# A change to a kernel

A Trainium2 kernel in Tile for eight cores. Each change is traced through the code before it is run; then its result is given, and at the end why.

## The inputs

From the reference program:

~~~python
kernel_name = 'mk_cond_seq_d2_seqx_r4_797be2'
~~~

The reference program's inputs, by name, type and shape, before any split over the cores:

~~~text
x: bfloat16 [8, 256, 256]
cond_256: bfloat16 [8, 64]
fside_BxS_0: bfloat16 [8, 256]
L0_cond_Wd: bfloat16 [128, 256]
L0_cond_bd: bfloat16 [128]
L0_cond_Wu: bfloat16 [256, 128]
L0_cond_bu: bfloat16 [256]
L0_cond_Wdd: bfloat16 [32768, 64]
L0_cond_bdd: bfloat16 [32768]
L0_cond_Wdu: bfloat16 [32768, 64]
L0_cond_bdu: bfloat16 [32768]
L1_cond_W_t1: bfloat16 [256, 64]
L1_cond_b_t1: bfloat16 [256]
L1_cond_W_t2: bfloat16 [256, 256]
L1_cond_b_t2: bfloat16 [256]
L1_cond_W_c: bfloat16 [1536, 256]
L1_cond_b_c: bfloat16 [1536]
L1_cond_W_qkv: bfloat16 [768, 256]
L1_cond_b_qkv: bfloat16 [768]
L1_cond_W_o: bfloat16 [256, 256]
L1_cond_b_o: bfloat16 [256]
L1_cond_W_f1: bfloat16 [1024, 256]
L1_cond_b_f1: bfloat16 [1024]
L1_cond_W_f2: bfloat16 [256, 1024]
L1_cond_b_f2: bfloat16 [256]
~~~

## The kernel

This version passes the check below.

~~~python
from contextlib import ExitStack
import concourse.bass as bass
import concourse.tile as tile
from concourse import mybir
from concourse.libnrt import (
    CoreAddress,
    get_dma_mask_from_physical,
    logical_to_physical_core_id,
)
from concourse.masks import make_identity
BF = mybir.dt.bfloat16
F32 = mybir.dt.float32
ACT = mybir.ActivationFunctionType
ALU = mybir.AluOpType
AX = mybir.AxisListType
ALL8 = ("core_a", "core_b", "hbm")
def input_shard_spec():
    return {
        "x": (ALL8, None, None),
        "fside_BxS_0": (ALL8, None),
        "L0_cond_Wdd": (ALL8, None),
        "L0_cond_Wdu": (ALL8, None),
        "L1_cond_W_f1": (ALL8, None),
        "L1_cond_W_f2": (None, ALL8),
    }
def kernel(tc, ins, outs):
    with tc.sbuf_pool(name="sb", bufs=1) as sb, tc.psum_pool(name="ps", bufs=1) as ps, ExitStack() as stack:
        _body(tc, ins, outs, sb, ps, stack)
def _body(tc, ins, outs, sb, ps, stack):
    nc = tc.nc
    out = outs[0]
    W = {k.split("cond_", 1)[1]: v for k, v in ins.items() if k.startswith("L")}
    x, cond, fside = ins["x"], ins["cond_256"], ins["fside_BxS_0"]
    def T(shape, name, dtype=BF):
        return sb.tile(shape, dtype, name=name)
    def bank(tag, bufs, name, dtype):
        return ps.tile([128, 512 if dtype == F32 else 1024], dtype, name=name, tag=tag, bufs=bufs)
    def gen(name, dtype=F32):
        return bank("g", 7, name, dtype)
    st = sb_ = gen
    recv = T([64, 1024], "recv")
    gout = T([128, 2, 7, 256], "gout")
    rw = T([128, 8, 512], "rw")
    cc = stack.enter_context(
        tc.collective(replica_groups=[list(range(8))], shared_outs=[recv[:], gout[:], rw[:]], sems=4))
    stack.enter_context(tc.manual_schedule(engines={mybir.EngineType.PE, mybir.EngineType.DVE,
                                                    mybir.EngineType.Activation, mybir.EngineType.SP,
                                                    mybir.EngineType.Pool}))
    pid = nc.gpsimd.partition_id()
    vec, act, pe, pool, sync = nc.vector, nc.scalar, nc.tensor, nc.gpsimd, nc.sync
    act.preload_act_table_set("natural_log_exp_and_others")
    cdup = T([8, 2, 64], "cdup")
    hw = T([128, 2, 32, 64], "hw")
    BA = T([128, 128], "BA")
    BT = T([128, 128], "BT")
    VB = T([128, 256], "VB")
    zer = T([128, 512], "zer")
    hblk = T([128, 32], "hblk")
    ident = T([128, 128], "ident")
    ident01 = T([128, 128], "ident01")
    identf = T([128, 128], "identf", F32)
    ones = T([128, 128], "ones")
    wqT = T([128, 2, 2, 4, 128], "wqT")
    mpad = T([128, 2, 4, 128], "mpad")
    vaug = T([128, 2, 16, 17], "vaug")
    epst = T([128, 1], "epst", F32)
    cblk = T([128, 2], "cblk")
    make_identity(nc, ident[:])
    vec.memset(zer[:], 0.0)
    vec.memset(BA[:], 0.0)
    vec.memset(hblk[:], 0.0)
    vec.memset(BT[:], 0.0)
    vec.memset(BT[0:4, :].rearrange("p (g e) -> p g e", e=32)[:, :, 16:17], 1.0)
    vec.memset(VB[:], 0.0)
    vec.memset(ones[:], 1.0)
    vec.memset(epst[:], 1e-5)
    vec.memset(cblk[:], 0.0)
    vec.memset(wqT[:], 0.0)
    vec.memset(mpad[:], 0.0)
    vec.memset(vaug[:], 1.0)
    def rows(v, n):
        return v.flatten().rearrange("(r c) -> r c", r=n)
    def nat(name, src, c):
        t = T([128, c, src.shape[1]], name)
        return t, dict(out=t[:], in_=src[:, :].rearrange("(c p) h -> p c h", p=128))
    wsrc = [W["Wdd"][:, :].rearrange("(p s) h -> p s h", s=32),
            W["Wdu"][:, :].rearrange("(p s) h -> p s h", s=32)]
    for sh in range(2):
        for m in range(2):
            eng = sync if m == 0 else act
            eng.dma_start(out=hw[:, m, sh * 16:sh * 16 + 16, :], in_=wsrc[m][:, sh * 16:sh * 16 + 16, :])
    sync.dma_start(out=cdup[:], in_=cond[:, :].unsqueeze(1).to_broadcast([8, 2, 64]))
    wt1, d = nat("wt1", W["W_t1"], 2)
    sync.dma_start(**d)
    wt2, d = nat("wt2", W["W_t2"], 2)
    sync.dma_start(**d)
    xn = T([128, 2, 256], "xn")
    act.dma_start(out=xn[:], in_=x[0].rearrange("(c p) d -> p c d", p=128))
    pool.dma_start(out=BA[32:33, :].rearrange("p (k h) -> p k h", k=2),
                   in_=cond[bass.ds(pid, 1), :].unsqueeze(1).to_broadcast([1, 2, 64]))
    RB = {}
    r0 = 0
    for nm, src, n in [("b_t1", W["b_t1"][:], 2), ("b_t2", W["b_t2"][:], 2), ("fs", fside[:, :], 2),
                       ("b_c", W["b_c"][:], 12), ("bd", W["bd"][:], 1)]:
        RB[nm] = r0
        pool.dma_start(out=BA[r0:r0 + n, :], in_=rows(src, n))
        r0 += n
    for k, nm in enumerate(("b_o", "b_f2")):
        pool.dma_start(out=BT[72 + 2 * k:74 + 2 * k, :], in_=rows(W[nm][:], 2))
    pool.dma_start(out=BT[64:72, :], in_=rows(W["b_f1"][:], 8))
    wc = T([128, 12, 256], "wc")
    wc_src = W["W_c"][:, :].rearrange("(c p) h -> p c h", p=128)
    wbase = T([64, 1024], "wbase")
    bbase = T([64, 1024], "bbase")
    def base_dma(dst, a, b):
        for m, nm in enumerate([a, b]):
            src = W[nm][:, :].flatten() if nm[0] == "W" else W[nm][:]
            sync.dma_start(out=dst[m:64:2, :], in_=src.rearrange("(q f) -> q f", f=1024))
    base_dma(wbase, "Wd", "Wu")
    base_dma(bbase, "bdd", "bdu")
    sync.dma_start(out=wc[:, 0:6, :], in_=wc_src[:, 0:6, :])
    sync.dma_start(out=VB[0:1, :], in_=rows(W["bu"][:], 1))
    resid = ps.tile([128, 2, 256], F32, name="resid", tag="resid", bufs=1)
    def warm(dst, n):
        for _ in range(n):
            pe.matmul(dst, lhsT=zer[:, 0:128], rhs=zer[:, 0:dst.shape[-1]], start=True, stop=True,
                      skip_group_check=True)
    warm(resid[:].rearrange("p a b -> p (a b)"), 7)
    WT = T([128, 32, 128], "WT")
    hsb = T([128, 32, 32], "hsb")
    def hwt(s0, n, eng, alloc):
        p = alloc(f"phw{s0}", BF)
        for i in range(n):
            for m in range(2):
                pe.transpose(p[64 * m:64 * m + 64, i * 128:(i + 1) * 128], hw[:, m, s0 + i, :], ident[:],
                             tile_position=(0, 64 * m))
        eng(out=WT[:, s0:s0 + n, :].rearrange("p s c -> p (s c)"), in_=p[:, 0:n * 128])
    def hyper(sh):
        p = sb_(f"phs{sh}")
        for j in range(4):
            rhs = WT[:, sh * 16:sh * 16 + 16, j * 32:j * 32 + 32].rearrange("k s c -> k c s")
            pe.matmul(p[32 * j:32 * j + 32, :], lhsT=hblk[:], rhs=rhs, start=True, stop=True,
                      tile_position=(0, 32 * j))
        return act.activation(out=hsb[:, :, sh * 16:sh * 16 + 16], in_=p[:].rearrange("p (c s) -> p c s", s=16),
                              func=ACT.Copy, scale=0.1)
    hwt(0, 8, vec.tensor_copy, st)
    hwt(8, 8, act.copy, st)
    pcb = gen("pcb", BF)
    pe.transpose(pcb[:, 0:8], cdup[:].rearrange("b k h -> b (k h)"), ident[0:8, 0:8])
    vec.tensor_copy(out=hblk[0:64, 0:32:4], in_=pcb[0:64, 0:8])
    vec.tensor_copy(out=hblk[64:128, 2:32:4], in_=pcb[64:128, 0:8])
    vec.tensor_scalar(out=ident01[:], in0=ident[:], scalar1=0.1, scalar2=None, op0=ALU.mult)
    hwt(16, 8, vec.tensor_copy, st)
    hwt(24, 4, act.copy, gen)
    hwt(28, 4, vec.tensor_copy, st)
    hyper(0)
    pxt = st("pxt", BF)
    for dc in range(2):
        for lt in range(2):
            pe.transpose(pxt[:, dc * 256 + lt * 128: dc * 256 + lt * 128 + 128],
                         xn[:, lt, dc * 128:(dc + 1) * 128], ident[:])
    for h in range(2):
        p = gen(f"phs1{h}")
        for j in range(4):
            rhs = WT[:, 16:32, j * 32 + 16 * h:j * 32 + 16 * h + 16].rearrange("k s c -> k c s")
            pe.matmul(p[32 * j:32 * j + 32, 0:256], lhsT=hblk[:], rhs=rhs, start=True, stop=True,
                      tile_position=(0, 32 * j))
        o_, i_ = hsb[:, 16 * h:16 * h + 16, 16:32], p[:, 0:256].rearrange("p (c s) -> p c s", s=16)
        if h == 0:
            vec.tensor_scalar(out=o_, in0=i_, scalar1=0.1, scalar2=None, op0=ALU.mult)
        else:
            last_h = act.activation(out=o_, in_=i_, func=ACT.Copy, scale=0.1)
    pt2 = st("pt2", BF)
    for kc in range(2):
        for oc in range(2):
            c = (kc * 2 + oc) * 128
            pe.transpose(pt2[:, c:c + 128], wt2[:, oc, kc * 128:(kc + 1) * 128], ident[:])
    pbt = gen("pbt", BF)
    pe.transpose(pbt[:, 0:128], wt1[:].rearrange("p c h -> p (c h)"), ident[:])
    wt1T = T([128, 128], "wt1T")
    vec.tensor_copy(out=wt1T[:], in_=pbt[:, 0:128])
    inc = cc.remote_dma_broadcast_einops(
        recv[:], hsb[:].rearrange("p c s -> p (c s)")[0:128:2, :],
        remote_sem=cc.sems[0], rearrange="R (j S m) f -> S (R j m) f", sizes={"j": 4, "m": 2})
    cc.wait_inc(cc.sems[0], inc, acquire=[recv[:]])
    gated = sync.dma_start(out=wc[:, 6:12, :], in_=wc_src[:, 6:12, :])
    tc.add_manual_dep(gated.ins, last_h.ins.name,
                      mybir.DependencyInfo(mybir.DependencyClass.Sync, mybir.DependencyReason.DATA),
                      reason="weights behind the exchange")
    wf1, d = nat("wf1", W["W_f1"], 1)
    sync.dma_start(**d)
    wf2, d = nat("wf2", W["W_f2"], 2)
    sync.dma_start(**d)
    wqkv, d = nat("wqkv", W["W_qkv"], 6)
    sync.dma_start(**d)
    sync.dma_start(out=BT[0:4, :].rearrange("s (g e) -> s g e", e=32)[:, :, 0:16],
                   in_=W["b_qkv"][0:256].rearrange("(s g d) -> s g d", s=4, d=16))
    sync.dma_start(out=BT[76:78, :], in_=rows(W["b_qkv"][512:768], 2))
    wo, d = nat("wo", W["W_o"], 2)
    sync.dma_start(**d)
    bcol = T([128, 32], "bcol", F32)
    def bc(nm, n):
        return bcol[:, RB[nm]:RB[nm] + n]
    pba = gen("pba", BF)
    pe.transpose(pba[:, 0:128], BA[:], ident[:])
    vec.tensor_copy(out=cblk[0:64, 0:1], in_=pba[0:64, 32:33])
    vec.tensor_copy(out=cblk[64:128, 1:2], in_=pba[64:128, 32:33])
    vec.tensor_copy(out=bcol[:], in_=pba[:, 0:32])
    wt2T = T([128, 2, 256], "wt2T")
    act.copy(out=wt2T[:].rearrange("p a b -> p (a b)"), in_=pt2[:, 0:512])
    pz = gen("pz")
    pe.matmul(pz[:, 0:2], lhsT=wt1T[:], rhs=cblk[:], start=True, stop=True)
    z = T([128, 2], "z", F32)
    u = T([128, 2], "u")
    vec.tensor_tensor(out=z[:], in0=pz[:, 0:2], in1=bc("b_t1", 2), op=ALU.add)
    def silu2(zt, ut, nm):
        th = T([128, 2], "th" + nm, F32)
        act.activation(out=th[:], in_=zt[:], func=ACT.Exp, scale=-1.0)
        vec.tensor_scalar(out=th[:], in0=th[:], scalar1=1.0, scalar2=None, op0=ALU.add)
        vec.reciprocal(out=th[:], in_=th[:])
        vec.tensor_tensor(out=ut[:], in0=th[:], in1=zt[:], op=ALU.mult)
    wcT = T([128, 2, 12, 128], "wcT")
    def wct(kc, c0, cn, eng):
        p = st(f"pwc{kc}{c0}", BF)
        for c in range(cn):
            pe.transpose(p[:, c * 128:(c + 1) * 128], wc[:, c0 + c, kc * 128:(kc + 1) * 128], ident[:])
        eng(out=wcT[:, kc, c0:c0 + cn, :].rearrange("p a b -> p (a b)"), in_=p[:, 0:cn * 128])
    bfs = T([128, 2], "bfs", F32)
    vec.tensor_tensor(out=bfs[:], in0=bc("b_t2", 2), in1=bc("fs", 2), op=ALU.add)
    silu2(z, u, "1")
    xT = T([128, 2, 256], "xT")
    vec.tensor_copy(out=xT[:].rearrange("p a b -> p (a b)"), in_=pxt[:, 0:512])
    pe.matmul(resid[:].rearrange("p a b -> p (a b)"), lhsT=ident[:], rhs=xn[:].rearrange("p a b -> p (a b)"),
              start=True, stop=False, skip_group_check=True)
    pl0 = [gen("pl00"), gen("pl01")]
    def l0w(src, idt, first, last):
        for c in range(8):
            n, h = divmod(c, 2)
            pe.matmul(pl0[h][:, n * 64:(n + 1) * 64], lhsT=src[:, c * 128:(c + 1) * 128], rhs=idt[0:64, 0:64],
                      start=(first and n == 0), stop=(last and n == 3), skip_group_check=True)
    l0w(wbase, ident, True, False)
    l0w(bbase, ident01, False, False)
    wct(0, 0, 6, vec.tensor_copy)
    pt = gen("pt")
    for oc in range(2):
        for kc in range(2):
            pe.matmul(pt[:, oc:oc + 1], lhsT=wt2T[:, kc, oc * 128:(oc + 1) * 128], rhs=u[:, kc:kc + 1],
                      start=(kc == 0), stop=(kc == 1))
    z2 = T([128, 2], "z2", F32)
    u2 = T([128, 2], "u2")
    vec.tensor_tensor(out=z2[:], in0=pt[:, 0:2], in1=bfs[:], op=ALU.add)
    silu2(z2, u2, "2")
    ccol = T([128, 12], "ccol", F32)
    wvT = T([128, 2, 256], "wvT")
    pqw = {}
    def wqkvt(kc):
        pq = st(f"pq{kc}", BF)
        for c in range(4):
            pe.transpose(pq[:, c * 128:(c + 1) * 128], wqkv[:, c, kc * 128:(kc + 1) * 128], ident[:])
        pqw[kc] = pq
    def wqe(kc, i):
        act.copy(out=wqT[:, i, kc, :, :].rearrange("p s (g e) -> p (s g) e", e=32)[:, :, 0:16],
                 in_=pqw[kc][:, i * 256:(i + 1) * 256].rearrange("p (g d) -> p g d", d=16))
    def wvt():
        p = gen("pqv", BF)
        for kc in range(2):
            for c in range(2):
                o = (kc * 2 + c) * 128
                pe.transpose(p[:, o:o + 128], wqkv[:, 4 + c, kc * 128:(kc + 1) * 128], ident[:])
        act.copy(out=wvT[:].rearrange("p a b -> p (a b)"), in_=p[:, 0:512])
    l0w(recv, ident, False, True)
    wct(1, 0, 6, act.copy)
    wdT = T([128, 2, 32, 4], "wdT")
    wuT = T([128, 32, 8], "wuT")
    for h, cp in ((0, vec.tensor_copy), (1, act.copy)):
        v = pl0[h][:, 0:256].rearrange("p (n q m) -> p q n m", n=4, q=32)
        cp(out=wdT[:, h, :, :], in_=v[:, :, :, 0])
        cp(out=wuT[:].rearrange("p q (n h) -> p h q n", h=2)[:, h, :, :], in_=v[:, :, :, 1])
    wct(0, 6, 6, vec.tensor_copy)
    for lt in range(2):
        pe.matmul(resid[:, lt, :], lhsT=ones[:], rhs=VB[:], start=False, stop=False, skip_group_check=True)
    pd = [gen("pd0"), gen("pd1")]
    dT = T([128, 256], "dT")
    for lt in range(2):
        l_ = slice(lt * 128, (lt + 1) * 128)
        for dh in range(2):
            pe.matmul(pd[lt][:, 0:128], lhsT=wdT[:, dh, :, :].rearrange("p q n -> p (q n)"), rhs=xT[:, dh, l_],
                      start=(dh == 0), stop=(dh == 1))
        if lt == 0:
            act.activation(out=dT[:, l_], in_=pd[lt][:, 0:128], func=ACT.Relu, bias=bc("bd", 1))
        else:
            vec.tensor_scalar(out=dT[:, l_], in0=pd[lt][:, 0:128], scalar1=bc("bd", 1), scalar2=0.0, op0=ALU.add,
                              op1=ALU.max)
    wct(1, 6, 6, act.copy)
    for lt in range(2):
        pe.matmul(resid[:, lt, :], lhsT=dT[:, lt * 128:(lt + 1) * 128], rhs=wuT[:].rearrange("p q c -> p (q c)"),
                  start=False, stop=False, skip_group_check=True)
    abias = T([128, 4], "abias", F32)
    diag = T([128, 8, 128], "diag")
    def mkdiag(eng, i):
        v = abias[:, i:i + 1] if i < 4 else ccol[:, 4 + i:5 + i]
        eng.tensor_scalar(out=diag[:, i, :], in0=ident[:], scalar1=v, scalar2=None, op0=ALU.mult)
    class LN:
        def __init__(self, nm, gc, bcl, per_lt=False):
            self.per_lt = per_lt
            self.nm, self.gc, self.bcl = nm, gc, bcl
            self.pT = None
            self.src = [resid[:, 0, :], resid[:, 1, :]]
            self.hT = T([128, 2, 256], "hT" + nm)
            self.hn = T([128, 2, 256], "hn" + nm)
            self.st = T([128, 2, 6], "st" + nm, F32)
            self.mv = T([128, 2, 2], "mv" + nm, F32)
            self.rs = T([128, 2], "rs" + nm, F32)
        def stats(self, lt):
            vec.bn_stats(out=self.st[:, lt, :], in_=self.src[lt])
            vec.bn_aggr(out=self.mv[:, lt, :], in_=self.st[:, lt, :])
        def rstd(self, lt):
            r = self.rs[:, lt:lt + 1]
            act.activation(out=r, in_=self.mv[:, lt, 1:2], func=ACT.Ln, bias=epst[:])
            act.activation(out=r, in_=r, func=ACT.Exp, scale=-0.5)
        def apply(self, lt):
            vec.tensor_scalar(out=self.hn[:, lt, :], in0=self.src[lt], scalar1=self.mv[:, lt, 0:1],
                              scalar2=self.rs[:, lt:lt + 1], op0=ALU.subtract, op1=ALU.mult)
        def trans(self, lt):
            if self.pT is None or (self.per_lt and lt == 1):
                self.pT = (self.pT or []) + [gen(f"pT{self.nm}{lt}{d}", BF) for d in range(1 if self.per_lt else 2)]
            for d in range(2):
                pe.transpose(self.slot(lt, d), self.hn[:, lt, d * 128:(d + 1) * 128], ident[:])
        def slot(self, lt, d):
            b, o = (lt, d) if self.per_lt else (d, lt)
            return self.pT[b][:, o * 128:(o + 1) * 128]
        def evac(self, lt, engs):
            for d in range(2):
                g = ccol[:, self.gc + d:self.gc + d + 1]
                b = ccol[:, self.bcl + d:self.bcl + d + 1]
                o_, i_ = self.hT[:, d, lt * 128:(lt + 1) * 128], self.slot(lt, d)
                if engs[d] is act:
                    act.activation(out=o_, in_=i_, func=ACT.Identity, scale=g, bias=b)
                else:
                    vec.tensor_scalar(out=o_, in0=i_, scalar1=g, scalar2=b, op0=ALU.mult, op1=ALU.add)
    wqkvt(0)
    wqkvt(1)
    pfw = st("pfw", BF)
    for kc in range(2):
        pe.transpose(pfw[:, kc * 128:(kc + 1) * 128], wf1[:, 0, kc * 128:(kc + 1) * 128], ident[:])
    for oc in range(2):
        pe.transpose(pfw[:, 256 + oc * 128:384 + oc * 128], wf2[:, oc, :], ident[:])
    pc = gen("pc")
    for c in range(12):
        for kc in range(2):
            pe.matmul(pc[:, c:c + 1], lhsT=wcT[:, kc, c, :], rhs=u2[:, kc:kc + 1], start=(kc == 0), stop=(kc == 1))
    ln1 = LN("a", 0, 2)
    ln1.stats(0)
    ln1.stats(1)
    ln1.rstd(0)
    ln1.rstd(1)
    fw = T([128, 512], "fw")
    vec.tensor_copy(out=fw[:], in_=pfw[:, 0:512])
    inc = cc.remote_dma_broadcast_einops(rw[:], fw[:], remote_sem=cc.sems[3], repeat="R p f -> S p R f")
    cc.wait_inc(cc.sems[3], inc, acquire=[rw[:]])
    wf2T = T([128, 8, 256], "wf2T")
    woT = T([128, 2, 256], "woT")
    def wot(p):
        for kc in range(2):
            for oc in range(2):
                c = (kc * 2 + oc) * 128
                pe.matmul(p[:, c:c + 128], lhsT=wo[:, oc, kc * 128:(kc + 1) * 128], rhs=diag[:, 4 + oc, :],
                          start=True, stop=True)
        vec.tensor_copy(out=woT[:].rearrange("p a b -> p (a b)"), in_=p[:])
    pbb = gen("pbb", BF)
    pe.transpose(pbb[:, 0:128], BT[:], ident[:])
    ln1.apply(0)
    vec.tensor_tensor(out=ccol[:], in0=pc[:, 0:12], in1=bc("b_c", 12), op=ALU.add)
    for i in (6, 7):
        mkdiag(pool, i)
    ln1.trans(0)
    ln1.apply(1)
    wqe(0, 0)
    wqe(1, 0)
    ln1.evac(0, (act, vec))
    wqe(0, 1)
    bvc = T([128, 2], "bvc")
    bqk = T([128, 4], "bqk", F32)
    vec.tensor_copy(out=bqk[:], in_=pbb[:, 0:4])
    p0 = [gen("pqk00"), gen("pqk01")]
    warm(p0[0][:], 1)
    ln1.trans(1)
    a2b = T([128, 256], "a2b")
    pa2 = gen("pa2")
    pe.matmul(pa2[:, 0:256], lhsT=ones[:], rhs=diag[:, 6:8, :].rearrange("p a b -> p (a b)"), start=True, stop=True)
    ln1.evac(1, (act, vec))
    wqe(1, 1)
    x1s = T([128, 256], "x1s", F32)
    vec.tensor_copy(out=x1s[:], in_=resid[:, 1, :])
    act.copy(out=a2b[:], in_=pa2[:, 0:256])
    vec.tensor_copy(out=bvc[:], in_=pbb[:, 76:78])
    vec.tensor_tensor(out=abias[:], in0=ccol[:, 8:12], in1=pbb[:, 72:76], op=ALU.mult)
    for i in (4, 5, 2, 3):
        mkdiag(pool, i)
    for k in range(4):
        pool.tensor_tensor(out=wf2T[:, 2 * k:2 * k + 2, :], in0=rw[:, 2 * k:2 * k + 2, 256:512],
                           in1=a2b[:].unsqueeze(1).to_broadcast([128, 2, 256]), op=ALU.mult)
    pool.tensor_copy(out=identf[:], in_=ident[:])
    hT = ln1.hT
    qk = T([128, 4, 2, 256], "qk")
    qA = T([128, 4, 256], "qA")
    osb = T([128, 2, 256], "osb")
    E = {}
    pqk = {}
    def proj(s, parts=(0, 1)):
        b = bqk[:, s:s + 1]
        def one(p, i, a=0, b=256):
            for kc in range(2):
                pe.matmul(p[:, i * 256 + a:i * 256 + b], lhsT=wqT[:, i, kc, s, :], rhs=hT[:, kc, a:b],
                          start=(kc == 0), stop=(kc == 1))
        if s == 0:
            for lt in range(2):
                for i in range(2):
                    one(p0[i], i, lt * 128, lt * 128 + 128)
            for i in range(2):
                o_, i_ = qk[:, s, i, :], p0[i][:, i * 256:(i + 1) * 256]
                if i == 0:
                    act.activation(out=o_, in_=i_, func=ACT.Identity, bias=b)
                else:
                    vec.tensor_scalar(out=o_, in0=i_, scalar1=b, scalar2=None, op0=ALU.add)
        else:
            if 0 in parts:
                pqk[s] = gen(f"pqk{s}")
            for i in parts:
                one(pqk[s], i)
    def qke(s, eng=None):
        if eng is vec:
            vec.tensor_scalar(out=qk[:, s, :, :].rearrange("p a b -> p (a b)"), in0=pqk[s][:],
                              scalar1=bqk[:, s:s + 1], scalar2=None, op0=ALU.add)
            return
        act.activation(out=qk[:, s, :, :].rearrange("p a b -> p (a b)"), in_=pqk[s][:], func=ACT.Identity,
                       bias=bqk[:, s:s + 1])
    def smax(s, g, n=0):
        p = sb_(f"pS{s}{g}")
        if n:
            warm(p[:], n)
        for qt in range(2):
            pe.matmul(p[:, qt * 256:(qt + 1) * 256], lhsT=qk[32 * g:32 * g + 32, s, 0, qt * 128:(qt + 1) * 128],
                      rhs=qk[32 * g:32 * g + 32, s, 1, :], start=True, stop=True, tile_position=(32 * g, 0))
        vec.tensor_reduce(out=mpad[:, :, s, 32 * g + 16:32 * g + 17].rearrange("p a b -> p (a b)"),
                          in_=p[:].rearrange("p (a b) -> p a b", b=256), axis=AX.X, op=ALU.max, negate=True)
    pvt = []
    def vproj():
        p = gen("pv")
        for lt in range(2):
            o_ = p[:, lt * 256:(lt + 1) * 256]
            for kc in range(2):
                pe.matmul(o_, lhsT=hT[:, kc, lt * 128:(lt + 1) * 128], rhs=wvT[:, kc, :], start=(kc == 0),
                          stop=(kc == 1))
        pvt.append(p)
    def vev():
        act.copy(out=vaug[:, :, :, 0:16], in_=pvt[0][:].rearrange("p (l h d) -> p l h d", l=2, d=16))
    pqa = {}
    def qaug(s, lo=0, hi=128, n=0, ev=True):
        p = gen(f"pqa{s}{lo}")
        if n:
            warm(p[:, 256:512], n)
        pos = None if hi - lo == 128 else (0, lo)
        pe.matmul(p[lo:hi, 0:256], lhsT=ident[:, lo:hi], rhs=qk[:, s, 0, :], start=True, stop=False,
                  skip_group_check=True, tile_position=pos)
        for qt in range(2):
            pe.matmul(p[lo:hi, qt * 128:(qt + 1) * 128], lhsT=mpad[:, qt, s, lo:hi], rhs=ident[:], start=False,
                      stop=(qt == 1), skip_group_check=True, tile_position=pos)
        pqa[s, lo] = p
        if ev:
            qae(s, lo, hi)
    def qae(s, lo=0, hi=128, cp=act.copy):
        cp(out=qA[lo:hi, s, :], in_=pqa[s, lo][lo:hi, 0:256])
    pst = {}
    def expo(s, g, n=0, ev=True):
        p = st(f"pst{s}{g}")
        if n:
            warm(p[:], n)
        for kt in range(2):
            pe.matmul(p[:, kt * 256:(kt + 1) * 256], lhsT=qk[32 * g:32 * g + 32, s, 1, kt * 128:(kt + 1) * 128],
                      rhs=qA[32 * g:32 * g + 32, s, :], start=True, stop=True, tile_position=(32 * g, 0))
        pst[s, g] = p
        if ev:
            ee(s, g)
    def ee(s, g):
        p = pst[s, g]
        e = T([128, 2, 256], f"E{s}{g}")
        act.activation(out=e[:].rearrange("p a b -> p (a b)"), in_=p[:], func=ACT.Exp, scale=0.25)
        E[s, g] = e
    def av(s, n=0, ev=True, gs=(0, 1, 2, 3)):
        if 0 in gs:
            p = gen(f"po{s}")
            if n:
                warm(p[:], n)
            pav[s] = p[:, 0:256].rearrange("p (a b c) -> p a b c", a=2, b=4)
        po = pav[s]
        for g in gs:
            for qt in range(2):
                for kt in range(2):
                    pe.matmul(po[:, qt, g, 0:17], lhsT=E[s, g][:, kt, qt * 128:(qt + 1) * 128],
                              rhs=vaug[:, kt, s * 4 + g, :], start=(kt == 0), stop=(kt == 1))
        if ev:
            ave(s)
    pav = {}
    def ave(s):
        po = pav[s]
        rc = T([128, 2, 4, 1], f"rc{s}", F32)
        vec.reciprocal(out=rc[:], in_=po[:, :, :, 16:17])
        vec.tensor_tensor(
            out=osb[:, :, s * 64:(s + 1) * 64].rearrange("p q (h d) -> p q h d", d=16),
            in0=po[:, :, :, 0:16], in1=rc[:].to_broadcast([128, 2, 4, 16]), op=ALU.mult)
    proj(0)
    wvt()
    smax(0, 0)
    smax(0, 1)
    proj(1)
    qke(1)
    smax(0, 2)
    smax(0, 3)
    qaug(0, 0, 64)
    smax(1, 0)
    smax(1, 1)
    proj(2, (0,))
    expo(0, 0)
    proj(2, (1,))
    qke(2)
    smax(1, 2)
    smax(1, 3)
    qaug(0, 64, 128)
    expo(0, 1)
    expo(0, 2)
    expo(0, 3, ev=False)
    smax(2, 0)
    smax(2, 1)
    qaug(1)
    ee(0, 3)
    proj(3)
    qke(3, vec)
    expo(1, 0)
    expo(1, 1)
    smax(2, 2)
    smax(2, 3)
    vproj()
    expo(1, 2, 1)
    expo(1, 3, 1, ev=False)
    smax(3, 0)
    smax(3, 1)
    vev()
    qaug(2)
    ee(1, 3)
    smax(3, 2, 1)
    expo(2, 0, 1)
    expo(2, 1)
    smax(3, 3)
    qaug(3, 0, 64)
    expo(2, 2)
    expo(2, 3)
    av(0, 0, False, (0, 1))
    pr1 = sb_("pr1")
    pe.matmul(pr1[:, 0:256], lhsT=identf[:], rhs=x1s[:], start=True, stop=False, skip_group_check=True)
    expo(3, 0, 0)
    expo(3, 1)
    qaug(3, 64, 128, ev=False)
    qae(3, 64, 128, vec.tensor_copy)
    av(0, 0, True, (2, 3))
    pw = gen("pwo")
    wot(pw)
    expo(3, 2)
    expo(3, 3)
    av(1, ev=False)
    oT = T([128, 2, 256], "oT")
    ln2 = LN("b", 4, 6, per_lt=True)
    gT = T([128, 2, 8, 128], "gT")
    x3 = T([128, 2, 256], "x3")
    pf = {}
    def f1bias(lt, hf):
        pf.setdefault(lt, []).append(gen(f"pff{lt}{hf}"))
        pe.matmul(pf[lt][hf][:], lhsT=BT[:],
                  rhs=ident[:, 64 + 4 * hf:64 + 4 * hf + 4].unsqueeze(2).to_broadcast([128, 4, 128]),
                  start=True, stop=False, skip_group_check=True)
    def otr(kc):
        ps_ = [gen(f"pot{kc}{lt}", BF) for lt in range(2 if kc else 1)]
        for lt in range(2):
            p = ps_[lt * kc]
            pe.transpose(p[:, lt * 128:lt * 128 + 128], osb[:, lt, kc * 128:(kc + 1) * 128], ident[:])
        return ps_
    def oproj(kc):
        for lt, dst in ((0, resid[:, 0, :]), (1, pr1[:, 0:256])):
            pe.matmul(dst, lhsT=oT[:, kc, lt * 128:(lt + 1) * 128], rhs=woT[:, kc, :], start=False,
                      stop=(kc == 1), skip_group_check=True)
    av(2, ev=False)
    pbv = gen("pbv")
    for oc in range(2):
        for kc in range(2):
            pe.matmul(pbv[:, oc:oc + 1], lhsT=woT[:, kc, oc * 128:(oc + 1) * 128], rhs=bvc[:, kc:kc + 1],
                      start=(kc == 0), stop=(kc == 1))
    ave(1)
    vec.tensor_tensor(out=abias[:, 0:2], in0=abias[:, 0:2], in1=pbv[:, 0:2], op=ALU.add)
    ave(2)
    for i in (0, 1):
        act.mul(diag[:, i, :], ident[:], abias[:, i:i + 1])
    f1bias(0, 0)
    av(3)
    po = otr(0)
    act.copy(out=oT[:, 0, :], in_=po[0][:, 0:256])
    f1bias(0, 1)
    for dst in (resid[:, 0, :], pr1[:, 0:256]):
        pe.matmul(dst, lhsT=ones[:], rhs=diag[:, 0:2, :].rearrange("p a b -> p (a b)"), start=False,
                  stop=False, skip_group_check=True)
    po = otr(1)
    vec.tensor_copy(out=oT[:, 1, 0:128], in_=po[0][:, 0:128])
    act.copy(out=oT[:, 1, 128:256], in_=po[1][:, 128:256])
    oproj(0)
    oproj(1)
    f1bias(1, 0)
    f1bias(1, 1)
    ln2.src[1] = pr1[:, 0:256]
    ln2.stats(0)
    ln2.rstd(0)
    ln2.stats(1)
    ln2.rstd(1)
    nc.scalar.preload_act_table(ACT.Gelu_apprx_tanh)
    ln2.apply(0)
    ln2.apply(1)
    def f1(lt):
        for hf in range(2):
            for kc in range(2):
                for c in range(4):
                    ff = hf * 4 + c
                    pe.matmul(pf[lt][hf][:, c * 128:(c + 1) * 128], lhsT=rw[:, ff, kc * 128:(kc + 1) * 128],
                              rhs=ln2.hT[:, kc, lt * 128:(lt + 1) * 128], start=False, stop=(c == 3 and kc == 1),
                              skip_group_check=True)
            act.activation(out=gT[:, lt, hf * 4:hf * 4 + 4, :].rearrange("p a b -> p (a b)"),
                           in_=pf[lt][hf][:], func=ACT.Gelu_apprx_tanh)
    def f2bias(lt):
        dst = resid[:, 0, :] if lt == 0 else pr1[:, 0:256]
        pe.matmul(dst, lhsT=ones[:], rhs=diag[:, 2:4, :].rearrange("p a b -> p (a b)"), start=False,
                  stop=False, skip_group_check=True)
    def f2(lt):
        dst = resid[:, 0, :] if lt == 0 else pr1[:, 0:256]
        for c in range(8):
            pe.matmul(dst, lhsT=gT[:, lt, c, :], rhs=wf2T[:, c, :], start=False, stop=(c == 7),
                      skip_group_check=True)
        vec.tensor_copy(out=x3[:, lt, :], in_=dst)
    warm(gen("wm")[:], 3)
    ln2.trans(0)
    ln2.evac(0, (vec, vec))
    ln2.trans(1)
    ln2.evac(1, (vec, vec))
    f2bias(0)
    f2bias(1)
    f1(0)
    f1(1)
    f2(0)
    f2(1)
    for lt in range(2):
        act.dma_start(out=out[0, lt * 128:(lt + 1) * 128, :], in_=x3[:, lt, :])
    for arm in tc.SwitchCoreId([mybir.EngineType.Pool, mybir.EngineType.SP], n=256):
        rank = arm.logical % 8
        node = arm.node_id_4
        base = arm.logical - rank
        p0 = logical_to_physical_core_id(base, node)
        if rank == 0:
            total = 0
            for r in range(1, 8):
                pr = logical_to_physical_core_id(base + r, node)
                total += bin(get_dma_mask_from_physical(pr, p0)).count("1")
            for lt in range(2):
                cc.wait_inc(cc.sems[1 + lt], total, acquire=[gout[:, lt, :, :]])
                sync.dma_start(out=out[1:8, lt * 128:(lt + 1) * 128, :].rearrange("r p d -> p r d"),
                               in_=gout[:, lt, :, :])
        else:
            tgt = CoreAddress.from_physical(p0)
            for lt in range(2):
                cc.remote_dma(gout[:, lt, rank - 1, :], x3[:, lt, :], remote_sem=cc.sems[1 + lt], pid=tgt.pnc,
                              routing_id=tgt.rid, dma_engine_mask=get_dma_mask_from_physical(arm.pa.phys, p0))
~~~

## The check

Each version is built for the chip and then run in the instruction-level simulator with its race detector on. The run must end, and the outputs must be finite and agree with the reference within bounds. A version can fail by a data race, a semaphore race, a deadlock, NaN or inf, wrong values, a read of memory that it has not written, or a refusal by the build. The simulator fills memory that was never written with NaN and refuses most reads of bytes that still belong to an earlier tile. Tile gives a tile its slot at its first write; tiles of one tag take their slots in the order in which the code first writes them, while other ready work may be reordered; a deadlock over slots is found when the kernel is built.

## Change 1, to the kernel above

~~~diff
--- before.py
+++ after.py
@@ -20,6 +20,7 @@
         "fside_BxS_0": (ALL8, None),
         "L0_cond_Wdd": (ALL8, None),
         "L0_cond_Wdu": (ALL8, None),
+        "L1_cond_W_c": (ALL8, None),
         "L1_cond_W_f1": (ALL8, None),
         "L1_cond_W_f2": (None, ALL8),
     }
@@ -41,8 +42,9 @@
     recv = T([64, 1024], "recv")
     gout = T([128, 2, 7, 256], "gout")
     rw = T([128, 8, 512], "rw")
+    rc = T([128, 8, 384], "rc")
     cc = stack.enter_context(
-        tc.collective(replica_groups=[list(range(8))], shared_outs=[recv[:], gout[:], rw[:]], sems=4))
+        tc.collective(replica_groups=[list(range(8))], shared_outs=[recv[:], gout[:], rw[:], rc[:]], sems=5))
     stack.enter_context(tc.manual_schedule(engines={mybir.EngineType.PE, mybir.EngineType.DVE,
                                                     mybir.EngineType.Activation, mybir.EngineType.SP,
                                                     mybir.EngineType.Pool}))
@@ -108,8 +110,8 @@
     for k, nm in enumerate(("b_o", "b_f2")):
         pool.dma_start(out=BT[72 + 2 * k:74 + 2 * k, :], in_=rows(W[nm][:], 2))
     pool.dma_start(out=BT[64:72, :], in_=rows(W["b_f1"][:], 8))
-    wc = T([128, 12, 256], "wc")
-    wc_src = W["W_c"][:, :].rearrange("(c p) h -> p c h", p=128)
+    wcs = T([96, 2, 256], "wcs")
+    sync.dma_start(out=wcs[:], in_=W["W_c"][:, :].rearrange("(p t) h -> p t h", t=2))
     wbase = T([64, 1024], "wbase")
     bbase = T([64, 1024], "bbase")
     def base_dma(dst, a, b):
@@ -118,7 +120,8 @@
             sync.dma_start(out=dst[m:64:2, :], in_=src.rearrange("(q f) -> q f", f=1024))
     base_dma(wbase, "Wd", "Wu")
     base_dma(bbase, "bdd", "bdu")
-    sync.dma_start(out=wc[:, 0:6, :], in_=wc_src[:, 0:6, :])
+    wqkv, d = nat("wqkv", W["W_qkv"], 6)
+    sync.dma_start(**d)
     sync.dma_start(out=VB[0:1, :], in_=rows(W["bu"][:], 1))
     resid = ps.tile([128, 2, 256], F32, name="resid", tag="resid", bufs=1)
     def warm(dst, n):
@@ -170,6 +173,14 @@
             vec.tensor_scalar(out=o_, in0=i_, scalar1=0.1, scalar2=None, op0=ALU.mult)
         else:
             last_h = act.activation(out=o_, in_=i_, func=ACT.Copy, scale=0.1)
+    pwcs = st("pwcs", BF)
+    for kc in range(2):
+        for t in range(2):
+            pe.transpose(pwcs[:, kc * 192 + t * 96:kc * 192 + t * 96 + 96], wcs[:, t, kc * 128:(kc + 1) * 128],
+                         ident[0:96, 0:96])
+    fwc = T([128, 384], "fwc")
+    act.copy(out=fwc[:].rearrange("p (k c t) -> p k t c", k=2, t=2),
+             in_=pwcs[:, 0:384].rearrange("p (k t c) -> p k t c", k=2, t=2))
     pt2 = st("pt2", BF)
     for kc in range(2):
         for oc in range(2):
@@ -183,15 +194,14 @@
         recv[:], hsb[:].rearrange("p c s -> p (c s)")[0:128:2, :],
         remote_sem=cc.sems[0], rearrange="R (j S m) f -> S (R j m) f", sizes={"j": 4, "m": 2})
     cc.wait_inc(cc.sems[0], inc, acquire=[recv[:]])
-    gated = sync.dma_start(out=wc[:, 6:12, :], in_=wc_src[:, 6:12, :])
+    inc = cc.remote_dma_broadcast_einops(rc[:], fwc[:], remote_sem=cc.sems[4], repeat="R p f -> S p R f")
+    cc.wait_inc(cc.sems[4], inc, acquire=[rc[:]])
+    wf1, d = nat("wf1", W["W_f1"], 1)
+    gated = sync.dma_start(**d)
     tc.add_manual_dep(gated.ins, last_h.ins.name,
                       mybir.DependencyInfo(mybir.DependencyClass.Sync, mybir.DependencyReason.DATA),
                       reason="weights behind the exchange")
-    wf1, d = nat("wf1", W["W_f1"], 1)
-    sync.dma_start(**d)
     wf2, d = nat("wf2", W["W_f2"], 2)
-    sync.dma_start(**d)
-    wqkv, d = nat("wqkv", W["W_qkv"], 6)
     sync.dma_start(**d)
     sync.dma_start(out=BT[0:4, :].rearrange("s (g e) -> s g e", e=32)[:, :, 0:16],
                    in_=W["b_qkv"][0:256].rearrange("(s g d) -> s g d", s=4, d=16))
@@ -213,43 +223,18 @@
     z = T([128, 2], "z", F32)
     u = T([128, 2], "u")
     vec.tensor_tensor(out=z[:], in0=pz[:, 0:2], in1=bc("b_t1", 2), op=ALU.add)
-    def silu2(zt, ut, nm):
+    def silu2(zt, ut, nm, between=lambda: None):
         th = T([128, 2], "th" + nm, F32)
         act.activation(out=th[:], in_=zt[:], func=ACT.Exp, scale=-1.0)
         vec.tensor_scalar(out=th[:], in0=th[:], scalar1=1.0, scalar2=None, op0=ALU.add)
+        between()
         vec.reciprocal(out=th[:], in_=th[:])
         vec.tensor_tensor(out=ut[:], in0=th[:], in1=zt[:], op=ALU.mult)
-    wcT = T([128, 2, 12, 128], "wcT")
-    def wct(kc, c0, cn, eng):
-        p = st(f"pwc{kc}{c0}", BF)
-        for c in range(cn):
-            pe.transpose(p[:, c * 128:(c + 1) * 128], wc[:, c0 + c, kc * 128:(kc + 1) * 128], ident[:])
-        eng(out=wcT[:, kc, c0:c0 + cn, :].rearrange("p a b -> p (a b)"), in_=p[:, 0:cn * 128])
     bfs = T([128, 2], "bfs", F32)
     vec.tensor_tensor(out=bfs[:], in0=bc("b_t2", 2), in1=bc("fs", 2), op=ALU.add)
     silu2(z, u, "1")
     xT = T([128, 2, 256], "xT")
-    vec.tensor_copy(out=xT[:].rearrange("p a b -> p (a b)"), in_=pxt[:, 0:512])
-    pe.matmul(resid[:].rearrange("p a b -> p (a b)"), lhsT=ident[:], rhs=xn[:].rearrange("p a b -> p (a b)"),
-              start=True, stop=False, skip_group_check=True)
-    pl0 = [gen("pl00"), gen("pl01")]
-    def l0w(src, idt, first, last):
-        for c in range(8):
-            n, h = divmod(c, 2)
-            pe.matmul(pl0[h][:, n * 64:(n + 1) * 64], lhsT=src[:, c * 128:(c + 1) * 128], rhs=idt[0:64, 0:64],
-                      start=(first and n == 0), stop=(last and n == 3), skip_group_check=True)
-    l0w(wbase, ident, True, False)
-    l0w(bbase, ident01, False, False)
-    wct(0, 0, 6, vec.tensor_copy)
-    pt = gen("pt")
-    for oc in range(2):
-        for kc in range(2):
-            pe.matmul(pt[:, oc:oc + 1], lhsT=wt2T[:, kc, oc * 128:(oc + 1) * 128], rhs=u[:, kc:kc + 1],
-                      start=(kc == 0), stop=(kc == 1))
-    z2 = T([128, 2], "z2", F32)
-    u2 = T([128, 2], "u2")
-    vec.tensor_tensor(out=z2[:], in0=pt[:, 0:2], in1=bfs[:], op=ALU.add)
-    silu2(z2, u2, "2")
+    act.copy(out=xT[:].rearrange("p a b -> p (a b)"), in_=pxt[:, 0:512])
     ccol = T([128, 12], "ccol", F32)
     wvT = T([128, 2, 256], "wvT")
     pqw = {}
@@ -268,30 +253,45 @@
                 o = (kc * 2 + c) * 128
                 pe.transpose(p[:, o:o + 128], wqkv[:, 4 + c, kc * 128:(kc + 1) * 128], ident[:])
         act.copy(out=wvT[:].rearrange("p a b -> p (a b)"), in_=p[:, 0:512])
+    pe.matmul(resid[:].rearrange("p a b -> p (a b)"), lhsT=ident[:], rhs=xn[:].rearrange("p a b -> p (a b)"),
+              start=True, stop=False, skip_group_check=True)
+    pl0 = [gen("pl00"), gen("pl01")]
+    def l0w(src, idt, first, last):
+        for c in range(8):
+            n, h = divmod(c, 2)
+            pe.matmul(pl0[h][:, n * 64:(n + 1) * 64], lhsT=src[:, c * 128:(c + 1) * 128], rhs=idt[0:64, 0:64],
+                      start=(first and n == 0), stop=(last and n == 3), skip_group_check=True)
+    l0w(wbase, ident, True, False)
+    l0w(bbase, ident01, False, False)
+    wqkvt(0)
+    wqe(0, 0)
     l0w(recv, ident, False, True)
-    wct(1, 0, 6, act.copy)
     wdT = T([128, 2, 32, 4], "wdT")
     wuT = T([128, 32, 8], "wuT")
     for h, cp in ((0, vec.tensor_copy), (1, act.copy)):
         v = pl0[h][:, 0:256].rearrange("p (n q m) -> p q n m", n=4, q=32)
         cp(out=wdT[:, h, :, :], in_=v[:, :, :, 0])
         cp(out=wuT[:].rearrange("p q (n h) -> p h q n", h=2)[:, h, :, :], in_=v[:, :, :, 1])
-    wct(0, 6, 6, vec.tensor_copy)
+    pt = gen("pt")
+    for oc in range(2):
+        for kc in range(2):
+            pe.matmul(pt[:, oc:oc + 1], lhsT=wt2T[:, kc, oc * 128:(oc + 1) * 128], rhs=u[:, kc:kc + 1],
+                      start=(kc == 0), stop=(kc == 1))
+    z2 = T([128, 2], "z2", F32)
+    u2 = T([128, 2], "u2")
+    vec.tensor_tensor(out=z2[:], in0=pt[:, 0:2], in1=bfs[:], op=ALU.add)
     for lt in range(2):
         pe.matmul(resid[:, lt, :], lhsT=ones[:], rhs=VB[:], start=False, stop=False, skip_group_check=True)
     pd = [gen("pd0"), gen("pd1")]
     dT = T([128, 256], "dT")
     for lt in range(2):
-        l_ = slice(lt * 128, (lt + 1) * 128)
         for dh in range(2):
-            pe.matmul(pd[lt][:, 0:128], lhsT=wdT[:, dh, :, :].rearrange("p q n -> p (q n)"), rhs=xT[:, dh, l_],
-                      start=(dh == 0), stop=(dh == 1))
-        if lt == 0:
-            act.activation(out=dT[:, l_], in_=pd[lt][:, 0:128], func=ACT.Relu, bias=bc("bd", 1))
-        else:
-            vec.tensor_scalar(out=dT[:, l_], in0=pd[lt][:, 0:128], scalar1=bc("bd", 1), scalar2=0.0, op0=ALU.add,
-                              op1=ALU.max)
-    wct(1, 6, 6, act.copy)
+            pe.matmul(pd[lt][:, 0:128], lhsT=wdT[:, dh, :, :].rearrange("p q n -> p (q n)"),
+                      rhs=xT[:, dh, lt * 128:(lt + 1) * 128], start=(dh == 0), stop=(dh == 1))
+    wqkvt(1)
+    silu2(z2, u2, "2", lambda: vec.tensor_scalar(out=dT[:, 128:256], in0=pd[1][:, 0:128], scalar1=bc("bd", 1),
+                                                 scalar2=0.0, op0=ALU.add, op1=ALU.max))
+    act.activation(out=dT[:, 0:128], in_=pd[0][:, 0:128], func=ACT.Relu, bias=bc("bd", 1))
     for lt in range(2):
         pe.matmul(resid[:, lt, :], lhsT=dT[:, lt * 128:(lt + 1) * 128], rhs=wuT[:].rearrange("p q c -> p (q c)"),
                   start=False, stop=False, skip_group_check=True)
@@ -338,26 +338,24 @@
                     act.activation(out=o_, in_=i_, func=ACT.Identity, scale=g, bias=b)
                 else:
                     vec.tensor_scalar(out=o_, in0=i_, scalar1=g, scalar2=b, op0=ALU.mult, op1=ALU.add)
-    wqkvt(0)
-    wqkvt(1)
-    pfw = st("pfw", BF)
-    for kc in range(2):
-        pe.transpose(pfw[:, kc * 128:(kc + 1) * 128], wf1[:, 0, kc * 128:(kc + 1) * 128], ident[:])
-    for oc in range(2):
-        pe.transpose(pfw[:, 256 + oc * 128:384 + oc * 128], wf2[:, oc, :], ident[:])
+    rcf = rc[:].rearrange("p r f -> p (r f)")
     pc = gen("pc")
     for c in range(12):
         for kc in range(2):
-            pe.matmul(pc[:, c:c + 1], lhsT=wcT[:, kc, c, :], rhs=u2[:, kc:kc + 1], start=(kc == 0), stop=(kc == 1))
+            o = [(u_ // 3) * 384 + kc * 192 + (u_ % 3) * 64 for u_ in (2 * c, 2 * c + 1)]
+            if o[1] - o[0] == 64:
+                w_ = rcf[:, o[0]:o[0] + 128]
+            else:
+                w_ = rcf[:, o[0]:o[0] + 512].rearrange("p (a b) -> p a b", b=256)[:, :, 0:64]
+            pe.matmul(pc[:, c:c + 1], lhsT=w_, rhs=u2[:, kc:kc + 1], start=(kc == 0), stop=(kc == 1))
     ln1 = LN("a", 0, 2)
     ln1.stats(0)
     ln1.stats(1)
+    wqe(0, 1)
     ln1.rstd(0)
+    wqe(1, 0)
     ln1.rstd(1)
-    fw = T([128, 512], "fw")
-    vec.tensor_copy(out=fw[:], in_=pfw[:, 0:512])
-    inc = cc.remote_dma_broadcast_einops(rw[:], fw[:], remote_sem=cc.sems[3], repeat="R p f -> S p R f")
-    cc.wait_inc(cc.sems[3], inc, acquire=[rw[:]])
+    wqe(1, 1)
     wf2T = T([128, 8, 256], "wf2T")
     woT = T([128, 2, 256], "woT")
     def wot(p):
@@ -375,10 +373,7 @@
         mkdiag(pool, i)
     ln1.trans(0)
     ln1.apply(1)
-    wqe(0, 0)
-    wqe(1, 0)
     ln1.evac(0, (act, vec))
-    wqe(0, 1)
     bvc = T([128, 2], "bvc")
     bqk = T([128, 4], "bqk", F32)
     vec.tensor_copy(out=bqk[:], in_=pbb[:, 0:4])
@@ -389,7 +384,15 @@
     pa2 = gen("pa2")
     pe.matmul(pa2[:, 0:256], lhsT=ones[:], rhs=diag[:, 6:8, :].rearrange("p a b -> p (a b)"), start=True, stop=True)
     ln1.evac(1, (act, vec))
-    wqe(1, 1)
+    pfw = st("pfw", BF)
+    for kc in range(2):
+        pe.transpose(pfw[:, kc * 128:(kc + 1) * 128], wf1[:, 0, kc * 128:(kc + 1) * 128], ident[:])
+    for oc in range(2):
+        pe.transpose(pfw[:, 256 + oc * 128:384 + oc * 128], wf2[:, oc, :], ident[:])
+    fw = T([128, 512], "fw")
+    vec.tensor_copy(out=fw[:], in_=pfw[:, 0:512])
+    inc = cc.remote_dma_broadcast_einops(rw[:], fw[:], remote_sem=cc.sems[3], repeat="R p f -> S p R f")
+    cc.wait_inc(cc.sems[3], inc, acquire=[rw[:]])
     x1s = T([128, 256], "x1s", F32)
     vec.tensor_copy(out=x1s[:], in_=resid[:, 1, :])
     act.copy(out=a2b[:], in_=pa2[:, 0:256])
~~~

### Trace

1. The diff, hunk by hunk.
 - Sharding: `L1_cond_W_c` becomes `(ALL8, None)`.
 - Collective: new shared tile `rc` [128, 8, 384], `sems=5`.
 - `wc` and its load go; `wcs` [96, 2, 256] is loaded on SP.
 - The `wqkv` load moves forward, ahead of `VB`.
 - `pwcs` (tag `g`) and `fwc` [128, 384] are added.
 - A broadcast of `fwc` into `rc` on `sems[4]`; the gated DMA becomes `wf1`.
 - `silu2` gains `between`; `wcT` and `wct` go; the `xT` copy moves to ACT.
 - `resid`, `pl0`, `l0w`, `pt` and `z2` are re-ordered; `wqkvt(0)`, `wqe(0, 0)` and `wqkvt(1)` move forward.
 - `pc` reads `rcf`, with new index arithmetic.
 - The remaining `wqe` calls move up; `pfw`, `fw` and the `rw` broadcast move down.

2. Shard shape. `pc` has 12 chunks of 128 rows, so the full `W_c` has 1536 rows, and each core holds 192. `"(p t) h -> p t h"` with t=2 gives [96, 2, 256], which matches `wcs`. The key still splits to `W_c`.

3. Does `fwc` hold the rows in natural order? `pwcs[:, kc*192 + t*96 + c]` is row 2c+t, column kc*128+p. The ACT copy reads `(k t c)` as `p k t c` and writes `(k c t)` viewed as `p k t c`, so `fwc[p, kc*192 + 2c + t]` is row 2c+t. For kc=1, t=1 the PSUM columns are 288..383, inside `0:384`. Each transpose has a 96-partition input, a [96, 96] identity and 128 output partitions. Counts of 96 2-byte elements at offsets of 192 bytes form whole aligned words, as the Trainium skill asks of a 2-byte transpose into PSUM. Values are right here.

4. The exchange. `repeat="R p f -> S p R f"` puts rank R's [128, 384] at `rc[:, R, :]`, in the same form as the passing `rw` broadcast. `cc.sems[4]` exists with `sems=5` and is used once, so no other increment can meet its wait. The writer, `fwc`, is complete before the send by its tile dependency; `acquire=[rc[:]]` precedes the reads in `pc`.

5. Index arithmetic in `pc`. Units of 64 rows: unit u lies on rank u//3 at local unit u%3, hence offset (u//3)*384 + kc*192 + (u%3)*64.
 - c=0, kc=0: u=0,1, o=[0, 64], contiguous, slice 0:128. Right.
 - c=1, kc=0: u=2,3, o=[128, 384], difference 256. Slice 128:640, viewed as [2, 256], first 64 of each: 128..191 and 384..447. Right.
 - c=2: u=4,5, o=[448, 512], contiguous.
 - c=4, kc=1: u=8,9, o=[2*384+192+128, 3*384+192] = [1088, 1344]; slice 1088:1600, in range.
 - c=7, kc=1: u=14,15, o=[1856, 2112]; slice 1856:2368, in range.
 - c=10, kc=0: u=20,21, o=[2432, 2688]; slice 2432:2944, in range.
 - c=10, kc=1: o=[2624, 2880]; slice 2624:3136.
 - c=11, kc=1: u=22,23, o=[7*384+192+64, +64] = [2944, 3008]; slice 2944:3072, exactly the end.

6. Is 3136 inside `rcf`? `rcf` is `rc` flattened to 8*384 = 3072 columns, so the slice for c=10, kc=1 names 64 columns past the end. The elements finally kept, 2624..2687 and 2880..2943, are all inside; only the intermediate slice overshoots. With clamping, as Python slices do, it has 3072-2624 = 448 columns, and `rearrange("p (a b) -> p a b", b=256)` cannot split 448 by 256. With a bounds assertion the slice itself is refused. Only an implementation that neither clamps nor tests the stop would yield a legal access pattern. Indexing is described as NumPy-like. Every schedule reaches this, because it occurs while the code is traced.

7. The crossing operand as a stationary operand: [128, 2, 64] with step 256. Partitions come from dim 0 alone and later dims are element steps, so the memory rule is met. The Trainium skill does not say that a stationary operand must be one contiguous run.

8. Slots of tag `g`, 7 buffers. Around the moved block: `pl00`, `pl01`, `pq0`, `pt`, `pd0`, `pd1`, `pq1` make seven at most. `pl00` and `pl01` are read out by the `wdT`/`wuT` copies, which precede the wait for `pt` on both copying engines. `pc` comes next, after `z2` has read `pt` and the Relu pair has read `pd`. Later `pq0` ends at `wqe(0, 1)` and `pq1` at `wqe(1, 1)`, both on ACT before `ln1.evac(0)`. Then `pbb`, two `pTa`, `pqk00`, `pqk01`, `pa2` are six live, and `pfw` is the seventh while `pc` has gone with `ccol`. No cycle shows.

9. Engine order. DVE in `silu2(z2, ...)`: the add on `th`, then the Relu half on `pd[1]`, then the reciprocal. `pd` on PE depends on `wdT` and `xT`, not `u2`, so the inserted reader does not wait on itself. ACT issues Exp for `z2` first, then Relu for `pd[0]`; neither needs the other.

10. Moved `rw` broadcast. Pool's `mkdiag` of 6 and 7 needs `ccol` only; the `wf2T` multiplications on Pool still come after `cc.wait_inc(cc.sems[3], ...)`. `f1` also reads `rw` much later. `wf1` and `wf2` are loaded before `pfw`.

11. Names and space. `rc` inside `ave` is a local name with tiles `rc0`..`rc3`. `wc` and `wcT` (6144 bytes each per partition) leave; `rc` 6144, `wcs` 1024 and `fwc` 768 arrive, so SBUF shrinks.

12. Weighing. The data path, semaphores and slots hold up. The one fault found is the slice `rcf[:, 2624:3136]` on a 3072-column view, certain to be met while the kernel is traced. Clamped, the rearrange fails; tested, the slice fails. It passes only if the stop is never looked at, since the bytes kept are in range. The forecast is a refusal when the kernel is built.

Verdict before the run: the build refuses it (chance of passing: 27 in 100).

### Result

The version was refused by the build.

~~~text
AssertionError: matmul: the stationary operand (lhsT) lowers to [[3072, 128], [256, 2], [1, 64]], which must be a [K, M] pattern with exactly one free dimension (got 3 dims including the partition dim); slice or rearrange lhsT so its free dims merge (the compiler back end: "RHS AP can only have one free dimension")
~~~

## Trying a fix

The build's assertion is about the stationary operand of a `pc` matmul: a stationary operand may have only one free dimension. At c=1, kc=0, units 2 and 3 lie on ranks 0 and 1, so `o` is [128, 384]. The difference is 256, and the new `else` branch makes `[[3072, 128], [256, 2], [1, 64]]`: the row pitch of `rcf`, two blocks 256 apart, 64 columns each. They cannot merge. Chunks 4, 7 and 10 have the same form; at c=10, kc=1 the stop 3136 also passes 3072. The repair must supply contiguous operands. Each 64-row unit is contiguous, so one matmul per unit into its half of the `pc` partitions does this and leaves the exchange alone. Both `kc` parts of a half are issued together, so each accumulation closes before the next opens.

~~~diff
--- before.py
+++ after.py
@@ -342,11 +342,10 @@
     pc = gen("pc")
     for c in range(12):
-        for kc in range(2):
-            o = [(u_ // 3) * 384 + kc * 192 + (u_ % 3) * 64 for u_ in (2 * c, 2 * c + 1)]
-            if o[1] - o[0] == 64:
-                w_ = rcf[:, o[0]:o[0] + 128]
-            else:
-                w_ = rcf[:, o[0]:o[0] + 512].rearrange("p (a b) -> p a b", b=256)[:, :, 0:64]
-            pe.matmul(pc[:, c:c + 1], lhsT=w_, rhs=u2[:, kc:kc + 1], start=(kc == 0), stop=(kc == 1))
+        for a in range(2):
+            u_ = 2 * c + a
+            for kc in range(2):
+                o = (u_ // 3) * 384 + kc * 192 + (u_ % 3) * 64
+                pe.matmul(pc[64 * a:64 * a + 64, c:c + 1], lhsT=rcf[:, o:o + 64], rhs=u2[:, kc:kc + 1],
+                          start=(kc == 0), stop=(kc == 1), tile_position=(0, 64 * a))
     ln1 = LN("a", 0, 2)
     ln1.stats(0)
~~~

Every `pc` operand becomes 64 adjacent columns, the last being 3008:3072, so neither the extra dimension nor the overshoot remains. Rows 64a to 64a+63 of each chunk reach the partitions that `ccol` expects. The same column tile at partition 64 is already used by `qaug(0, 64, 128)`. There are 48 matmuls instead of 24, with no added tile or space. What remains is a fault that the early refusal hid in the new exchange, the slots or the re-ordering; none shows, so a pass is likely. Chance of passing: 80 in 100.

The patched version passed the check.

The run confirms that the refusal is gone and that the moved exchange, slots and re-ordering pass with it; the patched version was not run on a chip. The patch cures the fault for the check and keeps the change. It gives up the 128-column operand in the eight chunks that cross no rank, though only chunks 1, 4, 7 and 10 needed splitting. Splitting those four alone, in the `else` branch, is another place to mend. "The repair must supply contiguous operands" is stricter than the rule: the message asks for exactly one free dimension, and adjacent columns are one way to have that.

## Why change 1 failed

The rule comes from the build's message: the free dimensions of `lhsT` must merge into one. That partitions come from dim 0 alone is a separate rule, and meeting it is not enough for a stationary operand.

Before the change, `wcT[:, kc, c, :]` gave every chunk 128 adjacent columns of one local tile. No chunk could straddle two ranks' blocks, so the rule was met without a test.

On a chip. The build refuses this version, so no program exists and nothing reaches a chip.

The trace in hindsight. The outcome was reached by a wrong cause. Step 7 saw the true one and let it go, on "does not say that a stationary operand must be one contiguous run", which is no ground for passing the operand.

Step 6 is false in "Only an implementation that neither clamps nor tests the stop would yield a legal access pattern": the pattern has two free dimensions however slices are treated, and c=1, kc=0 overshoots nothing.

Step 12 is false in "It passes only if the stop is never looked at": c=1 is refused before c=10 is traced. For the same reason "Every schedule reaches this" in step 6 and "certain to be met while the kernel is traced" in step 12 are false: the slice for c=10, kc=1 is never formed.

The overshoot is real arithmetic, 2624+512 = 3136 against 3072, but was not run. The patched version lacks it: its two slices for c=10, kc=1 end at 2688 and 2944, and its last slice of all ends at 3072.

To carry over. When a change feeds a matmul's `lhsT` from a gathered layout, write out the operand's step and count pairs for the first trip that crosses a rank. Outside the DoubleRow modes, if two runs do not merge into one free dimension, the build refuses it.
